# A change to a kernel

A Trainium2 kernel in raw Bass. Each change is traced through the code before it is run; then its result is given, and at the end why.

## The inputs

From the reference program:

~~~python
kernel_name = 'mk_gnn_resnorm_d1_gnn_r8_da2d11'
~~~

The reference program's inputs, by name, type and shape:

~~~text
x: float32 [6250, 128]
src: int32 [100000]
dst: int32 [100000]
L0_gnn_W_msg_1: float32 [128, 128]
L0_gnn_b_msg_1: float32 [128]
L0_gnn_W_msg_2: float32 [128, 128]
L0_gnn_b_msg_2: float32 [128]
L0_gnn_W_msg_3: float32 [128, 128]
L0_gnn_b_msg_3: float32 [128]
L0_gnn_W_att_1: float32 [256, 1]
L0_gnn_b_att_1: float32 [1]
L0_gnn_W_att_2: float32 [256, 1]
L0_gnn_b_att_2: float32 [1]
L0_gnn_W_att_3: float32 [256, 1]
L0_gnn_b_att_3: float32 [1]
L0_gnn_W_c1: float32 [256, 128]
L0_gnn_b_c1: float32 [128]
L0_gnn_W_c2: float32 [128, 128]
L0_gnn_b_c2: float32 [128]
~~~

## The kernel

This version passes the check below. Parts that the changes do not touch are left out, as marked.

~~~python
import itertools
import math
import numpy as np
import concourse.bass as bass
import concourse.mybir as mybir
from contextlib import ExitStack
P = 128
HEADS = 3
WIN = 48
TILES = 2
GROUP = TILES * P
ROW = P + HEADS
CHUNK = 4
COLS = CHUNK * P
UNIT = 8
DONE = float(1 << 20)
FAR = 64.0
BEYOND = 4096.0
PARTS = 3 * HEADS
CELL = 32
SUMS_AT = 64
FLT_MAX = 3.4028234663852886e38
EPS = 1e-5
DOWN = 2.0 ** 64
HOT = 3
HOT_GROUPS = 94
HOT_WIDTHS = (6, 9, 10)
PAIRS = 4
RING = 8
TWO, THREE = 2, 3
AHEAD = 3
NEAR = 6
HOTS = 4
Q_RING = 6
REGS = 16
class Straight:
    def __init__(self, nc):
        self.nc = nc
    def __enter__(self):
        return self
    def __exit__(self, *_):
        return False
    def sync(self, program):
        program(self.nc.sync)
    def scalar(self, program):
        program(self.nc.scalar)
    def vector(self, program):
        program(self.nc.vector)
    def gpsimd(self, program):
        program(self.nc.gpsimd)
    def tensor(self, program):
        program(self.nc.tensor)
def gnn_program(nc, x, x_t, src, dst, w_first, w_rest, b_rows, table, hot_table, near_table, q_table, out, n_edges):
    f32, bf16, i32 = mybir.dt.float32, mybir.dt.bfloat16, mybir.dt.int32
    ALU, ACT, AX = mybir.AluOpType, mybir.ActivationFunctionType, mybir.AxisListType.X
# ... lines 56 to 70 left out
    def blocks_of(c):
        return min(CHUNK, n_blocks - c * CHUNK)
    def width_of(g):
        if g < n_hot:
            return HOT_WIDTHS[g // CELL]
        share = min(1.0, (g // CELL + 1) * CELL / n_groups)
        mean = 2 * GROUP * n_nodes / n_edges * share
        return min(WIN, 4 * -(-int(mean + 12 * share + 2 + 3.99) // 4))
    COUNT_STEPS = -(-n_hot // PAIRS)
    HOT_AT = COUNT_STEPS + 2
    LONG = COUNT_STEPS
# ... lines 82 to 90 left out
    def nodes_of(c):
        return min(COLS, n_nodes - c * COLS)
    def block_nodes(i):
        return min(P, n_nodes - i * P)
    def tile_edges(g, h):
        return min(P, n_edges - g * GROUP - h * P)
    ctx = ExitStack()
    with ctx:
        def sb(name, shape, dt=f32):
            return ctx.enter_context(nc.sbuf_tensor(name, shape, dt))
        def sem(name):
            return ctx.enter_context(nc.semaphore(name))
# ... lines 103 to 137 left out
        FIN = max(6 * COLS, THREE * n_hot_w)
# ... lines 139 to 151 left out
        HOT_RING = PAIRS * TILES
# ... lines 153 to 186 left out
        WORK = 7536
        work = sb("work", [P, WORK])
        def area(at, *dims):
            n = 1
            for d in dims:
                n *= d
            view = work[:, at:at + n]
            if len(dims) == 2:
                view = view.rearrange("p (a b) -> p a b", a=dims[0])
            if len(dims) == 3:
                view = view.rearrange("p (a b c) -> p a b c", a=dims[0], b=dims[1])
            if len(dims) == 4:
                view = view.rearrange("p (a b c d) -> p a b c d", a=dims[0], b=dims[1], c=dims[2])
            return view, at + n
        bank = [ctx.enter_context(nc.psum_tensor(f"bank{i}", [P, 512], f32)) for i in range(8)]
# ... lines 202 to 204 left out
        T_RING = 5
# ... lines 206 to 217 left out
        COUNT_PIECES = 20
# ... lines 219 to 244 left out
        SPLIT_STEPS = 5
        def split_parts(dve, chain, blocks):
            value = per_node[:, blocks, 0:HEADS]
            for j in range(3):
                part = parts[:, blocks, j * HEADS:(j + 1) * HEADS]
                chain(dve.tensor_copy(part, value))
                if j < 2:
                    chain(dve.tensor_tensor(part_rest[:, blocks, :], value, part, ALU.subtract))
                    value = part_rest[:, blocks, :]
        def store_parts(sp):
            by_lane = q_table.rearrange("(p i) q -> p i q", i=n_blocks + 1)
            sp.wait_ge(s_split, SPLIT_STEPS * n_chunks)
            sp.dma_start(by_lane[0:P, :, :], parts[:, :, :]).then_inc(s_qt, 16)
            sp.dma_start(by_lane[P:P + WIN, 0:n_blocks, :], parts[0:WIN, 1:n_blocks + 1, :]).then_inc(s_qt, 16)
        DIST_STEPS = 4
        def node_distances(dve, chain, step, ends):
            if step == 0:
                chain(dve.tensor_reduce(win_col[:, :], dst_left[:, :, :], AX, ALU.min))
            elif step == 1:
                chain(dve.tensor_tensor(win_col[:, :], win_col[:, :], ends, ALU.min))
            elif step == 2:
                chain(dve.tensor_tensor(dist[:, :, :], dst_left[:, :, :],
                                        win_col[:, :].unsqueeze(2).to_broadcast([P, n_rows, GROUP]), ALU.subtract))
            else:
                chain(dve.tensor_scalar_min(dist_near[:, :, :], dist[:, :, :], FAR))
        def store_distances(sp, made, stored):
            sp.wait_ge(made, DIST_STEPS)
            sp.dma_start(near_table[:].rearrange("(r p e) -> p r e", r=n_rows, e=GROUP),
                         dist_near[:, :, :]).then_inc(stored, 16)
        def chained(eng, s):
            count = [0]
            def chain(instruction):
                count[0] += 1
                instruction.then_inc(s, 1)
                eng.wait_ge(s, count[0])
            return chain
        def column(v):
            return v.rearrange("(p o) -> p o", o=1)
        with Straight(nc) as block:
            @block.sync
            def _(sp):
                def load_x(c):
                    n = nodes_of(c)
                    if c >= T_RING:
                        sp.wait_ge(s_l3, c - T_RING + 1)
                    sp.dma_start(x_ring[:, c % T_RING, 0:n], x_t[:, c * COLS:c * COLS + n]).then_inc(s_x[c], 16)
                def store_rows(c):
                    n = nodes_of(c)
                    sp.wait_ge(s_row, c + 1)
                    if n == COLS:
                        to = table[c * COLS:(c + 1) * COLS, :].rearrange("(i p) f -> p i f", p=P)
                        of = rows[:, c % THREE, :, :]
                    else:
                        to, of = table[c * COLS:n_nodes, :], rows[0:n, c % THREE, 0, :]
                    sp.dma_start(to, of).then_inc(s_tab[c % THREE], 16)
# ... lines 300 to 363 left out
                def splits_at(s):
                    if s < n_chunks - 1:
                        return range(max(s - 2, 0), max(s - 1, 0))
                    return {n_chunks - 1: [], n_chunks: [n_chunks - 3, n_chunks - 2],
                            n_chunks + 1: [n_chunks - 1]}[s]
# ... lines 369 to 464 left out
                            pe.matmul(bank[L3_BANK + c % 2][0:m, i * P:(i + 1) * P],
                                      h2[:, c % 2, i * P:i * P + m], w3[:, :], start=True, stop=True)
                            last = pe.matmul(bank[LOGIT_BANK + c % 2][0:m, i * 6:(i + 1) * 6],
                                             x_ring[:, c % T_RING, i * P:i * P + m], w_logit[:, :],
                                             start=True, stop=True)
                        last.then_inc(s_l3, 1)
        gath, at = area(0, RING * CHUNK, ROW)
        short_most = max(len(u) * TILES * width_of(g) for u in again_order for g in u)
        n_wt = HEADS * max(THREE * short_most, TWO * columns_most)
        wt, at = area(at, 1, n_wt)
        mask, at = area(at, THREE, columns_most)
        logit, at = area(at, TWO, UNIT * HEADS)
        expo, at = area(at, TWO, UNIT * HEADS)
        a_col, at = area(at, THREE, UNIT, HEADS + 1)
        upper, on = side[SUMS_AT:SUMS_AT + WIN, :], n_win
        gap = upper[:, on:on + COLS // 2].bitcast(bf16)
        on += COLS // 2
        hot = upper[:, on:on + HOTS * COLS // 2].bitcast(bf16)
        on += HOTS * COLS // 2
        n_q = Q_RING * UNIT // TILES * PARTS // 2
        q_win = upper[:, on:on + n_q].bitcast(bf16).rearrange("p (j q) -> p j q", j=Q_RING)
        assert on + n_q == upper_words
        most = max(HOT_WIDTHS)
        start_hot, at = area(at, (hot_nodes + most) // 2)
        start_hot = start_hot.bitcast(bf16)
        tally_rows, at = area(at, most * (HEADS + 1) // 2)
        tally_rows = tally_rows.bitcast(bf16).rearrange("p (j k) -> p j k", k=HEADS + 1)
        at_free = at
        hit = logits_or_x[:, 0:n_rows * GROUP].rearrange("p (r e) -> p r e", e=GROUP)
        assert n_rows * GROUP <= HEADS * hot_nodes
        BLOCKS = 4
        hot_block, at = area(at, BLOCKS, 1 + ROW)
        assert at <= WORK
        LOGITS_BANK, SUM_BANKS, MASK_BANK, EXP_BANK, SIDE_BANKS = 1, (0, 2), 3, 4, (5, 6, 7)
        assert HOT * P <= HEADS * P and (HEADS + 1) * P <= 512
        LEFT_STEPS, LEFT_PE, LEFT_END = (0, 15, 16, 17), 18, 19
        assert LEFT_END < HOT_AT - 4 and LEFT_PE * PAIRS < n_hot
        COUNT_BANKS = SIDE_BANKS + (EXP_BANK,)
        FOUR = len(COUNT_BANKS)
        LEFT_FREE = (LEFT_PE + 1) * PAIRS - FOUR + 1
        LEFT_NEXT = (LEFT_PE + 1) * PAIRS
        LEFT_BANK = COUNT_BANKS[LEFT_NEXT % FOUR]
        hot_end = HOT_AT + n_blocks + 2
        HOT_ADDED = 3
        INDEX_STEPS = 5 + len(range(0, n_hot, CELL))
        edges = [0, CELL, SUMS_AT, n_hot]
        assert HOT_WIDTHS[0] <= HOT_WIDTHS[1] <= HOT_WIDTHS[2] and SUMS_AT == 2 * CELL
        tally_parts = [(slice(0, n_hot), d) for d in range(HOT_WIDTHS[0])]
        tally_parts += [(slice(a, b), d) for j, (a, b) in enumerate(zip(edges, edges[1:]))
                        for d in range(HOT_WIDTHS[0], HOT_WIDTHS[j])]
        assert LEFT_STEPS[0] + len(tally_parts) < LEFT_STEPS[1]
        sizes = [CHUNK] * (n_blocks // CHUNK - 1)
        rest = n_blocks - sum(sizes) - 1
        sizes += [rest - rest // 2, rest // 2, 1]
        finals = [(sum(sizes[:c]), nb) for c, nb in enumerate(sizes)]
        FINAL_EVERY, FINAL_STEPS = (4, 3), 8
        LAST, LAST_FROM = len(finals) - 1, 2
        A, B, C = LAST - 3, LAST - 2, LAST - 1
        assert finals[LAST][1] == 1 and finals[B][1] <= LAST_FROM and finals[C][1] <= LAST_FROM
        def expected_end(c):
            share = math.sqrt(min(1.0, sum(finals[c]) * P / n_nodes))
            most = share * n_edges + 6 * math.sqrt(share * (1 - share) * n_edges)
            return min(len(first_order) - 1, sum(u[-1] < int(most / GROUP) for u in first_order))
        U = len(first_order)
        final_at = []
        for c in range(A):
            at_least = final_at[-1] + FINAL_EVERY[c % 2] if final_at else hot_end + HOT_ADDED
            final_at.append(max(at_least, expected_end(c) + 2))
        final_at += [expected_end(A) + 1, expected_end(B) + 1]
        assert final_at[A - 1] + 3 <= final_at[A] == U - 9 and final_at[B] == U - 5 and expected_end(C) <= U - 3
        ready = [at - 2 for at in final_at[:A]] + [expected_end(A), expected_end(B), expected_end(C), U - 1]
        final_tail = {
            U - 4: [(B, 1), (A, 5)],
            U - 3: [(B, 2), (A, 6)],
            U - 2: [(B, 3), (A, 7)],
            U - 1: [(C, 0), (B, 4), (LAST, 0), (LAST, 1), (C, 1), (LAST, 2), (C, 2), (B, 5), (LAST, 3), (C, 3),
                    (LAST, 4), (LAST, 5), (C, 4), (B, 6), (C, 5), (LAST, 6), (C, 6), (LAST, 7), (B, 7), (C, 7)],
        }
        LATE_AT = U - 20
        assert hot_end < LATE_AT
        def first_slot(c):
            return LAST_FROM if c == LAST else 0
        def line(c):
            return 2 if c == LAST else c % 2
        def user(c, n):
            return c - n if c < LAST else c - 2 * n
        def of(sems, c):
            return sems[int(c == LAST)]
        def rank(c):
            return c if c < LAST else 0
        def ahead(c):
            return range(c) if c < LAST else range(0)
        def least_node(i):
            return max([0] + [sum(finals[c]) * P for c in range(len(finals)) if ready[c] < i])
        node_limits = [0] * n_groups
        for i, u in enumerate(first_order):
            for g in u:
                node_limits[g] = least_node(i)
        limit_runs = [(a, len(list(run))) for a, run in itertools.groupby(node_limits)]
        limit = work[0:1, at_free:at_free + n_groups]
        s_first = sem("s_first")
        s_prep = sem("s_prep")
        s_capped = sem("s_capped")
        s_ptr = sem("s_ptr")
        s_left = sem("s_left")
        s_least = sem("s_least")
        s_gath = [sem(f"s_gath{j}") for j in range(RING)]
        s_fill = sem("s_fill")
        s_nt = sem("s_nt")
        s_near = [sem(f"s_near{j}") for j in range(NEAR)]
        s_qw = [sem(f"s_qw{j}") for j in range(Q_RING)]
        s_gap = sem("s_gap")
        s_hot = sem("s_hot")
        s_eq = sem("s_eq")
        s_q = sem("s_q")
        s_qs = sem("s_qs")
        s_lg = sem("s_lg")
        s_exp = sem("s_exp")
        s_a = sem("s_a")
        s_mask = sem("s_mask")
        s_mcopy = sem("s_mcopy")
        s_wt = sem("s_wt")
        s_ix = sem("s_ix")
        s_oh = sem("s_oh")
        s_lod = sem("s_lod")
        s_lo = sem("s_lo")
        s_ct = sem("s_ct")
        s_cadd = sem("s_cadd")
        s_ones = sem("s_ones")
        s_hl = sem("s_hl")
        s_hb = [sem(f"s_hb{j}") for j in range(BLOCKS)]
        s_hr = sem("s_hr")
        s_he = sem("s_he")
        s_hw = sem("s_hw")
        s_hm = sem("s_hm")
        s_hd = sem("s_hd")
        s_tally = sem("s_tally")
        s_hc = sem("s_hc")
        s_hp = sem("s_hp")
        s_ha = sem("s_ha")
        s_sum = sem("s_sum")
        s_acc = sem("s_acc")
        s_fxl = sem("s_fxl")
        s_xl = sem("s_xl")
        s_xf = [sem(f"s_xf{j}") for j in range(3)]
        s_xg = [sem(f"s_xg{j}") for j in range(3)]
        s_ft = [sem(f"s_ft{j}") for j in range(TWO)]
        s_fs = [sem(f"s_fs{j}") for j in range(TWO)]
        s_fu = [sem(f"s_fu{j}") for j in range(TWO)]
        s_fk = [sem(f"s_fk{j}") for j in range(TWO)]
        s_fv = [sem(f"s_fv{j}") for j in range(TWO)]
        s_fr = [sem(f"s_fr{j}") for j in range(TWO)]
        s_fh = [sem(f"s_fh{j}") for j in range(TWO)]
        s_f2 = [sem(f"s_f2{j}") for j in range(TWO)]
        s_fx = sem("s_fx")
        s_fy = [sem(f"s_fy{j}") for j in range(TWO)]
        s_fd = [sem(f"s_fd{j}") for j in range(TWO)]
        s_fi = [sem(f"s_fi{j}") for j in range(TWO)]
        s_fn = [sem(f"s_fn{j}") for j in range(TWO)]
        s_fo = [sem(f"s_fo{j}") for j in range(3)]
        s_last = sem("s_last")
        def final_banks(c):
            return (EXP_BANK, EXP_BANK, LOGITS_BANK) if c == LAST else SIDE_BANKS
        def turned_bank(c):
            return MASK_BANK if c == LAST else SIDE_BANKS[0]
        def halves(c):
            return [range(a, min(a + 2, finals[c][1])) for a in range(0, finals[c][1], 2)]
        def halves_to(c, half):
            return sum(len(halves(d)) for d in ahead(c)) + half + 1
        ADDED = HEADS - 1
        def scaled_to(c, half):
            return sum(ADDED * finals[d][1] for d in ahead(c)) + ADDED * sum(len(b) for b in halves(c)[:half + 1])
        def all_scaled(c):
            return scaled_to(c, len(halves(c)) - 1)
        def rows_of_final(c, ring, of):
            b, nb = finals[c]
            at = first_slot(c)
            whole = min(nb, n_nodes // P - b)
            pieces = []
            if whole > 0:
                pieces.append((ring[:, c % 2, at:at + whole, :],
                               of[b * P:(b + whole) * P, :].rearrange("(i p) f -> p i f", p=P)))
            if whole < nb:
                left = n_nodes - (b + whole) * P
                pieces.append((ring[0:left, c % 2, at + whole, :], of[(b + whole) * P:n_nodes, :]))
            return pieces
        x_late = hot_logit[:, :, :].rearrange("p a d -> p (a d)").rearrange("p (i f) -> p i f", f=P)
        late_at = [sum(finals[d][1] for d in range(B, c)) for c in range(B, LAST + 1)]
        n_late = sum(finals[c][1] for c in range(B, LAST + 1))
        assert n_late * P <= TWO * hot_nodes
        def x_of(c):
            nb = finals[c][1]
            if c >= B:
                return x_late[:, late_at[c - B]:late_at[c - B] + nb, :]
            return x_fin[:, c % 2, first_slot(c):first_slot(c) + nb, :]
        def late_bias(dve):
            dve.wait_ge(s_wu, 32)
            dve.wait_ge(s_xl, 32)
            here = x_late[:, 0:n_late, :]
            dve.tensor_tensor(here, here, bc2_all[:, :].unsqueeze(1).to_broadcast([P, n_late, P]),
                              ALU.add).then_inc(s_fxl, 1)
        def pieces_to(c):
            return sum(len(rows_of_final(d, x_fin, x)) for d in range(c + 1) if line(d) == line(c))
        def final_pe(pe, c, step, summed):
            b, nb = finals[c]
            at = first_slot(c)
            FIRST_BANK, SECOND_BANK, THIRD_BANK = final_banks(c)
            if step == 0:
                if c == 0:
                    pe.wait_ge(s_wu, 32)
                if summed is not None:
                    if c == 0:
                        pe.wait_ge(s_ha, 2 * HOT)
                    pe.wait_ge(s_acc, summed)
                if 1 <= c < LAST:
                    pe.wait_ge(of(s_fv, c), all_scaled(c - 1))
                for i in range(nb):
                    last = pe.transpose(bank[turned_bank(c)][:, i * 4:(i + 1) * 4],
                                        sums_all[:, (b + i) * P:(b + i + 1) * P],
                                        ident[SUMS_AT:SUMS_AT + 4, SUMS_AT:SUMS_AT + 4])
                last.then_inc(of(s_ft, c), 1)
            elif step in (1, 2) and step <= len(halves(c)):
                half = step - 1
                if half >= 1:
                    pe.wait_ge(of(s_fv, c), scaled_to(c, half - 1))
                elif c < LAST:
                    pe.wait_ge(of(s_fs, c), 3 * c + 1)
                for i in halves(c)[half]:
                    to = bank[(FIRST_BANK, SECOND_BANK)[i % 2]]
                    nodes = slice((b + i) * P, (b + i + 1) * P)
                    for k in range(HEADS):
                        last = pe.matmul(to[:, k * P:(k + 1) * P], acc[:, k, nodes], wc1[:, 1, :],
                                         start=True, stop=True)
                last.then_inc(of(s_fu, c), 1)
            elif step == 3:
                if 1 <= c < LAST:
                    pe.wait_ge(of(s_fy, c), FINAL_Y * (c - 1) + 1)
                pe.wait_ge(s_xg[line(c)], 16 * (c // 2 + 1 if c < LAST else 1))
                pe.matmul(bank[THIRD_BANK][:, 0:nb * P], wc1[:, 0, :], x_cols[:, c % 2, at * P:(at + nb) * P],
                          start=True, stop=False)
                pe.wait_ge(of(s_fv, c), all_scaled(c))
                for i in range(nb):
                    last = pe.matmul(bank[THIRD_BANK][:, i * P:(i + 1) * P], v_fin[:, at + i, :], ident[:, :],
                                     start=False, stop=i == nb - 1)
                last.then_inc(of(s_fr, c), 1)
            elif step == 4:
                pe.wait_ge(of(s_fh, c), rank(c) + 1)
                for i in range(nb):
                    last = pe.matmul(bank[THIRD_BANK][:, i * P:(i + 1) * P],
                                     hidden[:, (at + i) * P:(at + i + 1) * P], wc2[:, :], start=True, stop=True)
                last.then_inc(of(s_f2, c), 1)
        FINAL_Y, FINAL_FIT = 3, 5
        def final_act(act, c, step):
            nb, two, at = finals[c][1], c % 2, first_slot(c)
            mine = slice(at, at + nb)
            FIRST_BANK, SECOND_BANK, THIRD_BANK = final_banks(c)
            if step in (2, 3) and step - 1 <= len(halves(c)):
                half = step - 2
                act.wait_ge(of(s_fu, c), halves_to(c, half))
                if half == 0:
                    act.wait_ge(of(s_fs, c), 3 * (rank(c) + 1))
                    if c >= 1:
                        act.wait_ge(s_fr[0], user(c, 1) + 1)
                for i in halves(c)[half]:
                    act.activation(v_fin[:, at + i, :], bank[(FIRST_BANK, SECOND_BANK)[i % 2]][:, 0:P], ACT.Copy,
                                   scale=scale[:, two, at + i, 0:1]).then_inc(of(s_fk, c), 1)
            elif step == 4:
                if c == 0:
                    act.wait_ge(s_wu, 32)
                act.wait_ge(of(s_fr, c), rank(c) + 1)
                if c >= 1:
                    act.wait_ge(s_f2[0], user(c, 1) + 1)
                act.activation(hidden[:, at * P:(at + nb) * P], bank[THIRD_BANK][:, 0:nb * P], ACT.Relu,
                               bias=bc1[:, 0:1]).then_inc(of(s_fh, c), 1)
            elif step == 6:
                act.wait_ge(of(s_fy, c), FINAL_Y * (rank(c) + 1))
                act.activation(spread[:, two, mine], moments[:, two, mine, 1], ACT.Ln,
                               bias=eps_col[:, 0:1], scale=1.0 / DOWN).then_inc(of(s_fd, c), 1)
                act.wait_ge(of(s_fd, c), 2 * rank(c) + 1)
                act.activation(spread[:, two, mine], spread[:, two, mine], ACT.Exp,
                               bias=down_col[:, 0:1], scale=-0.5).then_inc(of(s_fd, c), 1)
            elif step == 7:
                act.wait_ge(of(s_fi, c), FINAL_FIT * (rank(c) + 1))
                for i in range(nb):
                    last = act.activation(y_fin[:, two, at + i, :], y_fin[:, two, at + i, :], ACT.Identity,
                                          bias=shift[:, two, at + i:at + i + 1],
                                          scale=spread[:, two, at + i:at + i + 1])
                last.then_inc(of(s_fn, c), 1)
        def final_dve(dve, c, step):
            nb, two, at = finals[c][1], c % 2, first_slot(c)
            mine = slice(at, at + nb)
            FIRST_BANK, SECOND_BANK, THIRD_BANK = final_banks(c)
            if step == 1:
                if c == 0:
                    dve.wait_ge(s_wu, 32)
                dve.wait_ge(of(s_ft, c), rank(c) + 1)
                if 1 <= c < LAST:
                    dve.wait_ge(of(s_fv, c), all_scaled(c - 1))
                sums = node_sums[:, two, mine, :]
                dve.tensor_scalar_max(sums, bank[turned_bank(c)][:, 0:nb * 4].rearrange(
                    "p (i j) -> p i j", j=4), 1.0).then_inc(of(s_fs, c), 1)
# ... lines 766 to 768 left out
                dve.scalar_tensor_tensor(scale[:, two, mine, :], sums[:, :, 0:HEADS], 1.0 / HEADS,
                                         sums[:, :, HEADS:HEADS + 1].to_broadcast([P, nb, HEADS]),
                                         ALU.mult, ALU.mult).then_inc(of(s_fs, c), 1)
            elif step in (2, 3) and step - 1 <= len(halves(c)):
                half = step - 2
                blocks = halves(c)[half]
# ... lines 775 to 777 left out
                for k in range(1, HEADS):
                    if k >= 2:
                        dve.wait_ge(of(s_fv, c), done + (k - 1) * len(blocks))
                    for i in blocks:
                        dve.scalar_tensor_tensor(v_fin[:, at + i, :],
                                                 bank[(FIRST_BANK, SECOND_BANK)[i % 2]][:, k * P:(k + 1) * P],
                                                 scale[:, two, at + i, k:k + 1], v_fin[:, at + i, :],
                                                 ALU.mult, ALU.add).then_inc(of(s_fv, c), 1)
            elif step == 4 and c < B:
                here = x_of(c)
                dve.wait_ge(s_xf[line(c)], 16 * pieces_to(c))
                dve.tensor_tensor(here, here, bc2_all[:, :].unsqueeze(1).to_broadcast([P, nb, P]),
                                  ALU.add).then_inc(s_fx, 1)
            elif step == 5:
                dve.wait_ge(of(s_f2, c), rank(c) + 1)
                if c < B:
                    dve.wait_ge(s_fx, c + 1)
                else:
                    dve.wait_ge(s_fxl, 1)
                if c >= 2:
# ... lines 798 to 807 left out
                last.then_inc(of(s_fy, c), 1)
            elif step == 6:
                dve.wait_ge(of(s_fd, c), 2 * (rank(c) + 1))
                near, fit, done = spread[:, two, mine], refine[:, mine], FINAL_FIT * rank(c)
# ... lines 812 to 822 left out
        def final_sp(sp):
            def load(c):
                if c >= 2:
                    sp.wait_ge(s_fy[0], FINAL_Y * user(c, 2) + 1)
                    sp.wait_ge(s_fr[0], user(c, 2) + 1)
                if c < B:
                    for to, of_x in rows_of_final(c, x_fin, x):
                        sp.dma_start(to, of_x).then_inc(s_xf[line(c)], 16)
                b, nb = finals[c]
                at, n = first_slot(c) * P, min(nb * P, n_nodes - b * P)
                sp.dma_start(x_cols[:, c % 2, at:at + n], x_t[:, b * P:b * P + n]).then_inc(s_xg[line(c)], 16)
            def load_late():
                b = finals[B][0]
                whole = n_nodes // P - b
                left = n_nodes - (b + whole) * P
                assert whole == n_late - 1
                sp.dma_start(x_late[:, 0:whole, :], x[b * P:(b + whole) * P, :].rearrange(
                    "(i p) f -> p i f", p=P)).then_inc(s_xl, 16)
                sp.dma_start(x_late[0:left, whole, :], x[(b + whole) * P:n_nodes, :]).then_inc(s_xl, 16)
            def load_behind(c):
                for d in [c + 2] + [LAST] * (c + 2 == B):
                    if d < LAST or c + 2 == B:
                        load(d)
            def store(c):
                sp.wait_ge(of(s_fn, c), rank(c) + 1)
                for of_y, to in rows_of_final(c, y_fin, out):
                    sp.dma_start(to, of_y).then_inc(s_fo[line(c)], 16)
            def stored():
                for j in range(3):
                    sp.wait_ge(s_fo[j], 16 * pieces_to(max(c for c in range(len(finals)) if line(c) == j)))
            return load, load_late, load_behind, store, stored
        def edge_pass(first):
            order = first_order if first else again_order
            n_units = len(order)
            places = [2 if first and i < LONG else 1 for i in range(n_units)]
            place = [sum(places[:i]) for i in range(n_units)]
            def taken(i, ring):
                return sum(at < place[i] + places[i] - ring for at in place) - 1
            def uses(i, ring):
                return sum(place[n] % ring == place[i] % ring for n in range(i + 1))
            def groups_to(i):
                return sum(len(u) for u in order[:i + 1])
            def n_tiles(i):
                return len(order[i]) * TILES
            def width(i):
                return width_of(order[i][0])
            n_long = sum(n > 1 for n in places)
            assert all(n > 1 for n in places[:n_long])
            def wt_of(i):
                at = i % TWO * HEADS * columns_most if i < n_long else i % THREE * HEADS * short_most
                return wt[:, 0, at:at + n_tiles(i) * HEADS * width(i)].rearrange("p (t q) -> p t q", t=n_tiles(i))
            def wt_user(i):
                return i - TWO if i < n_long else max(i - THREE, n_long - 1 if i < n_long + THREE else 0)
            def hot_of(i):
                at = place[i] % HOTS * COLS
                return hot[0:WIN, at:at + len(order[i]) * GROUP]
            def mask_of(i):
                return mask[:, i % THREE, 0:n_tiles(i) * width(i)].rearrange("p (t w) -> p t w", t=n_tiles(i))
            def rows_of(i):
                at = place[i] % RING * CHUNK
                return gath[:, at:at + n_tiles(i), :]
            def tiles_at(i, h):
                return max(0, min(CHUNK, n_tiles(i) - h * CHUNK))
            def rows_landed(eng, i):
                for h in range(places[i]):
                    slot = (place[i] + h) % RING
                    eng.wait_ge(s_gath[slot], 16 * sum(tiles_at(n, k) for n in range(i + 1) for k in range(places[n])
                                                       if (place[n] + k) % RING == slot))
            def near_of(i):
                at = place[i] % NEAR * COLS
                return near[:, at:at + len(order[i]) * GROUP]
            def near_landed(eng, i):
                eng.wait_ge(s_near[place[i] % NEAR], 16 * uses(i, NEAR))
            def q_landed(eng, i):
                eng.wait_ge(s_qw[i % Q_RING], 16 * sum(len(order[n]) for n in range(i % Q_RING, i + 1, Q_RING)))
            def final_steps(i):
                if not first:
                    return []
                if i in final_tail:
                    return final_tail[i]
                here = [(c, i - at) for c, at in enumerate(final_at) if 0 <= i - at < FINAL_STEPS]
                return [e for e in here if e[1] == 1] + [e for e in here if e[1] != 1]
            n_steps = n_units
            def by_dve(i):
                return first and HOT_AT <= i - AHEAD < HOT_AT + n_blocks
            def made_by(i, dve):
                return sum(-(-n_tiles(n) // CHUNK) for n in range(i) if by_dve(n) == dve)
            def distances_made(eng, step):
                eng.wait_ge(s_dist if first else s_prep, step)
            def prepared(eng, step):
                eng.wait_ge(s_prep, step if first else step + DIST_STEPS)
            def near_used(eng, i):
                if by_dve(i):
                    eng.wait_ge(s_eq, made_by(i + 1, True))
                else:
                    eng.wait_ge(s_gap, made_by(i + 1, False))
            def one_hot_ready(eng, i):
                if by_dve(i):
                    eng.wait_ge(s_eq, made_by(i + 1, True))
                else:
                    eng.wait_ge(s_hot, made_by(i + 1, False))
            def window_registers(eng, end=n_groups, most=lambda g: n_nodes):
                regs = {}
                def window(g):
                    if g not in regs:
                        n = min(REGS - g % REGS, end - g)
                        fresh = [eng.alloc_register(f"win{first}_{g + j}") for j in range(n)]
                        eng.load(fresh, win_row[0:1, g:g + n])
                        for j in range(n):
                            regs[g + j] = eng.snap(fresh[j], donate=True, min_val=0, max_val=most(g + j))
                    return regs.pop(g)
                return window
            with Straight(nc) if first else nc.Block() as block:
# ... lines 936 to 954 left out
                def _(sp):
                    def load_near(i):
                        n = len(order[i]) * GROUP
                        if taken(i, NEAR) >= 0:
                            near_used(sp, taken(i, NEAR))
                        at = order[i][0] * GROUP
                        sp.dma_start(near_of(i), near_table[at:at + n].partition_broadcast(WIN)).then_inc(
                            s_near[place[i] % NEAR], 16)
                    window = window_registers(sp)
                    def load_q(i):
                        if i >= Q_RING:
                            sp.wait_ge(s_q, i - Q_RING + 1)
                        for j, g in enumerate(order[i]):
                            node = window(g)
                            row = (node % P) * (n_blocks + 1) + node // P
                            sp.dma_start(q_win[0:WIN, i % Q_RING, j * PARTS:(j + 1) * PARTS],
                                         q_table[bass.ds(row, WIN, step=n_blocks + 1), :]).then_inc(s_qw[i % Q_RING], 16)
                    def load_block(b):
                        if b >= BLOCKS:
                            sp.wait_ge(s_hm, b - BLOCKS + 1)
                        m = block_nodes(b)
                        if b == 0:
                            sp.wait_ge(s_ones, 1)
                            for j in range(THREE):
                                sp.wait_ge(s_tab[j], 16 * len(range(j, n_chunks, THREE)))
                        sp.dma_start(hot_block[0:m, b % BLOCKS, 1:1 + ROW],
                                     table[b * P:b * P + m, :]).then_inc(s_hb[b % BLOCKS], 16)
                    load, load_late, load_behind, store, stored = final_sp(sp)
                    if not first:
                        store_distances(sp, s_prep, s_nt)
                    sp.wait_ge(s_nt1 if first else s_nt, 16)
                    full = sum(at + n <= NEAR for at, n in zip(place, places))
                    for i in range(full):
# ... lines 988 to 995 left out
                    HOT_STORES = HOT_AT // 2
# ... lines 997 to 1030 left out
                def _(pe):
                    even = bank[SIDE_BANKS[0]]
                    distances_made(pe, 2)
                    for r in range(n_rows):
# ... lines 1035 to 1043 left out
                    def edge_q(i):
                        q_landed(pe, i)
                        one_hot_ready(pe, i)
                        if i >= 1:
                            pe.wait_ge(s_qs, i)
                        for t in range(n_tiles(i)):
                            last = pe.matmul(bank[LOGITS_BANK][:, t * PARTS:(t + 1) * PARTS],
                                             hot_of(i)[:, t * P:(t + 1) * P],
                                             q_win[0:WIN, i % Q_RING, t // TILES * PARTS:(t // TILES + 1) * PARTS],
                                             start=True, stop=True)
                        last.then_inc(s_q, 1)
                    def add_edges(i):
                        sums, rows_here, w = bank[SUM_BANKS[i % TWO]], rows_of(i), width(i)
                        pe.wait_ge(s_wt, i + 1)
                        if i >= TWO:
# ... lines 1059 to 1085 left out
                    def hot_edges(b):
                        m = block_nodes(b)
                        rows_here = hot_block[0:m, b % BLOCKS, 0:1 + P]
                        if b == 0:
                            pe.wait_ge(s_cadd, n_hot)
                            for h in range(HOT):
                                pe.matmul(bank[SIDE_BANKS[h]][:, 0:HEADS * (P + 1)], zero_col[:, 0:1].to_broadcast([P, P]),
                                          zero_col[:, 0:1].to_broadcast([P, HEADS * (P + 1)]), start=True, stop=False)
                        pe.wait_ge(s_hb[b % BLOCKS], 16 * (b // BLOCKS + 1))
                        pe.wait_ge(s_hw, HEADS * (b + 1))
                        for h in range(HOT):
                            for k in range(HEADS):
                                last = pe.matmul(bank[SIDE_BANKS[h]][:, k * (P + 1):(k + 1) * (P + 1)],
                                                 hot_wt[0:m, b % THREE, k, h * P:(h + 1) * P], rows_here,
                                                 start=False, stop=b == n_blocks - 1 and k == HEADS - 1)
                        last.then_inc(s_hm, 1)
                    def turn_hot():
                        pe.wait_ge(s_hd, 2)
                        for h in range(HOT):
                            pe.wait_ge(s_hc, h + 1)
                            to = bank[SIDE_BANKS[h]]
                            for k in range(HEADS):
                                pe.transpose(to[:, k * P:(k + 1) * P], hot_out[:, h, k, 1:1 + P], ident[:, :])
# ... lines 1109 to 1137 left out
                def _(act):
                    def hot_logits(b, k):
                        m = block_nodes(b)
                        if b == 0:
                            act.wait_ge(s_hl, 16 * (HEADS * HOT + 1))
                            act.wait_ge(s_cadd, n_hot)
                        act.wait_ge(s_hb[b % BLOCKS], 16 * (b // BLOCKS + 1))
                        n = HEADS * b + k
                        if n >= TWO:
                            act.wait_ge(s_he, n - TWO + 1)
                        act.activation(hot_logit[0:m, n % TWO, :], hot_ld[0:m, k, :], ACT.Relu,
                                       bias=hot_block[0:m, b % BLOCKS, 1 + P + k:2 + P + k]).then_inc(s_hr, 1)
                    def hot_exp(b, k):
                        m, n = block_nodes(b), HEADS * b + k
                        act.wait_ge(s_hr, n + 1)
                        if n >= 1:
                            act.wait_ge(s_hw, n)
                        act.activation(bank[EXP_BANK][0:m, 0:hot_nodes], hot_logit[0:m, n % TWO, :],
                                       ACT.Exp).then_inc(s_he, 1)
# ... lines 1157 to 1173 left out
                    def exps(i):
                        n = n_tiles(i) * HEADS
                        act.wait_ge(s_lg, i + 1)
                        if i >= TWO:
                            act.wait_ge(s_a, i - TWO + 1)
                        act.activation(expo[:, i % TWO, 0:n], logit[:, i % TWO, 0:n], ACT.Exp).then_inc(s_exp, 1)
# ... lines 1180 to 1196 left out
                    def tally(n):
                        cell, d = tally_parts[n]
                        if n == 0:
                            act.wait_ge(s_left, 1)
                            act.wait_ge(s_hd, 1)
                        else:
                            act.wait_ge(s_tally, 2 * n)
                        act.activation(same[cell, :], hit[cell, 0, :], ACT.Abs, bias=columns[cell, d:d + 1],
                                       scale=-1.0).then_inc(s_tally, 1)
                        act.wait_ge(s_tally, 2 * n + 1)
                        act.activation(same[cell, :], same[cell, :], ACT.Relu, bias=one_col[cell, 0:1], scale=-1.0,
                                       accum_out=tally_sum[cell, d:d + 1]).then_inc(s_tally, 1)
                    def mask_copy(i):
                        act.wait_ge(s_mask, i + 1)
                        if i >= 1:
                            act.wait_ge(s_wt, i)
                        n = n_tiles(i) * width(i)
                        act.copy(bank[MASK_BANK][:, 0:n], mask_of(i).rearrange("p t w -> p (t w)")).then_inc(s_mcopy, 1)
                    mask_copy(0)
                    for i in range(AHEAD):
# ... lines 1217 to 1244 left out
                def _(dve):
# ... lines 1246 to 1251 left out
                    dve.wait_ge(s_ptr, 1)
                    chain(dve.tensor_copy(win_row[0:1, :], bank[SIDE_BANKS[0]][0:1, 0:n_win]))
                    dve.memset(a_col[:, :, :, HEADS:HEADS + 1], 1.0).then_inc(s_fill, 1)
                    for h in range(TILES):
                        dve.wait_ge(s_ptr, 2 + h)
                        chain(dve.tensor_copy(dst_t[:, :, h], bank[h][:, 0:n_groups]))
                    if first:
# ... lines 1259 to 1262 left out
                        chain(last)
                        chain(dve.tensor_tensor(limit[0:1, :], bank[SIDE_BANKS[0]][0:1, 0:n_groups], limit[0:1, :],
                                                ALU.is_lt))
                        chain(dve.tensor_reduce(late[:, :], limit[0:1, :], AX, ALU.max))
# ... lines 1267 to 1285 left out
                    def one_hots(step):
                        for g in range(step * PAIRS, min((step + 1) * PAIRS, n_hot)):
                            n = width_of(g) * n_blocks
                            if g >= PAIRS:
                                dve.wait_ge(s_ct, (g - PAIRS + 1) * TILES)
                            for h in range(TILES):
                                t = g * TILES + h
                                dve.tensor_scalar(hot_comb[:, t % HOT_RING, 0:n], iota16[:, 0:n],
                                                  comb_t[:, g, h:h + 1], None, ALU.is_equal).then_inc(s_oh, 1)
                    def add_counts(step):
                        if step == 0:
                            dve.wait_ge(s_zero, zeroed)
                        for g in range(step * PAIRS, min((step + 1) * PAIRS, n_hot)):
                            w = width_of(g)
                            start = hot_window(g)
                            dve.wait_ge(s_ct, (g + 1) * TILES)
                            if g >= 1:
                                dve.wait_ge(s_cadd, g)
                            here = counts[:, :, bass.ds(start, w)]
                            dve.tensor_tensor(here, here, bank[COUNT_BANKS[g % FOUR]][:, 0:w * n_blocks].rearrange(
                                "p (b d) -> p b d", d=w), ALU.add).then_inc(s_cadd, 1)
                    def tally_hot():
                        dve.memset(tally_sum[:, :], 0.0)
                        dve.memset(tally_rows[:, :, :], 0.0)
                        dve.memset(start_hot[:, 0:most], 0.0)
                        dve.tensor_scalar(start_hot[0:n_hot, most:most + hot_nodes], iota16[0:n_hot, 0:hot_nodes],
                                          win_col[0:n_hot, 0:1], None, ALU.is_equal).then_inc(s_hd, 1)
                    def tally_done():
                        dve.wait_ge(s_hd, 1)
                        dve.wait_ge(s_tally, 2 * len(tally_parts))
                        dve.tensor_copy(tally_rows[0:n_hot, :, HEADS], tally_sum[0:n_hot, :]).then_inc(s_hd, 1)
                    def hot_weights(b, k):
                        m, n = block_nodes(b), HEADS * b + k
                        dve.wait_ge(s_he, n + 1)
                        if b >= THREE:
                            dve.wait_ge(s_hm, b - THREE + 1)
                        dve.scalar_tensor_tensor(hot_wt[0:m, b % THREE, k, :], bank[EXP_BANK][0:m, 0:hot_nodes],
                                                 FLT_MAX, counts[0:m, b, :], ALU.min, ALU.mult).then_inc(s_hw, 1)
                    def copy_hot():
                        dve.wait_ge(s_hm, n_blocks)
                        for h in range(HOT):
                            dve.tensor_copy(hot_out[:, h, :, :], bank[SIDE_BANKS[h]][:, 0:HEADS * (P + 1)].rearrange(
                                "p (k f) -> p k f", k=HEADS)).then_inc(s_hc, 1)
                    def add_hot(done):
                        dve.wait_ge(s_acc, done)
                        for h in range(HOT):
                            nodes = slice(h * P, (h + 1) * P)
                            dve.wait_ge(s_hp, h + 1)
                            of = bank[SIDE_BANKS[h]]
                            dve.tensor_tensor(acc[:, 0:HEADS, nodes], acc[:, 0:HEADS, nodes],
                                              of[:, 0:HEADS * P].rearrange("p (k d) -> p k d", k=HEADS),
# ... lines 1337 to 1341 left out
                    def one_hot(i):
                        if taken(i, HOTS) >= 0:
                            dve.wait_ge(s_q, taken(i, HOTS) + 1)
                        near_landed(dve, i)
                        dve.tensor_scalar(hot_of(i), near_of(i), less_col[0:WIN, 0:1], 0.0, ALU.add, ALU.is_equal).then_inc(s_eq, 1)
                    def left(step):
# ... lines 1348 to 1350 left out
                        if step == 0:
                            last = dve.tensor_tensor(hit[:, :, :], dst_left[:, :, :],
                                                     win_col[:, :].unsqueeze(2).to_broadcast([P, n_rows, GROUP]),
                                                     ALU.subtract)
                        elif step == 1:
                            last = dve.tensor_tensor(hit[:, :, :], hit[:, :, :],
                                                     wide[:, :].unsqueeze(2).to_broadcast([P, n_rows, GROUP]),
                                                     ALU.is_lt)
                        elif step == 2:
                            last = dve.scalar_tensor_tensor(dst_left[:, :, :], hit[:, :, :], DONE, dst_left[:, :, :],
                                                            ALU.mult, ALU.add)
                        else:
                            last = dve.tensor_reduce(least[:, :], dst_left[:, :, :].rearrange("p r e -> p (r e)"),
                                                     AX, ALU.min)
                        last.then_inc(s_left, 1)
                    def another_pass():
                        dve.wait_ge(s_least, 1)
                        dve.tensor_reduce(least_all[:, :], bank[LEFT_BANK][0:1, 0:P], AX,
                                          ALU.min).then_inc(s_left, 1)
                        dve.wait_ge(s_left, len(LEFT_STEPS) + 1)
                        if first:
                            dve.scalar_tensor_tensor(more[:, :], least_all[:, :], DONE, late[:, :],
                                                     ALU.is_lt, ALU.max).then_inc(s_left, 1)
                        else:
                            dve.tensor_scalar(more[:, :], least_all[:, :], DONE, None, ALU.is_lt).then_inc(s_left, 1)
                    window = window_registers(dve)
                    def masks(i):
                        u = order[i]
                        if i >= THREE:
                            dve.wait_ge(s_sum, groups_to(i - THREE))
                        n, w = n_tiles(i), width(i)
                        at = dst_t[:, u[0]:u[-1] + 1, :].rearrange("p g h -> p (g h)")
                        dve.tensor_tensor(mask_of(i),
                                          columns[:, 0:w].unsqueeze(1).to_broadcast([P, n, w]),
                                          at.unsqueeze(2).to_broadcast([P, n, w]),
                                          ALU.is_equal).then_inc(s_mask, 1)
                    def logits_of(i):
                        n = n_tiles(i)
                        mine = logit[:, i % TWO, 0:n * HEADS].rearrange("p (t k) -> p t k", k=HEADS)
                        dve.wait_ge(s_q, i + 1)
                        dve.tensor_reduce(mine, bank[LOGITS_BANK][:, 0:n * PARTS].rearrange(
                            "p (t j k) -> p t k j", j=3, k=HEADS), AX, ALU.add).then_inc(s_qs, 1)
                        rows_landed(dve, i)
                        dve.wait_ge(s_qs, i + 1)
                        dve.tensor_tensor(mine, mine, rows_of(i)[:, 0:n, P:ROW], ALU.add).then_inc(s_lg, 1)
                    def weights(i):
# ... lines 1397 to 1405 left out
                        dve.tensor_tensor(wt_of(i).rearrange("p t (k w) -> p t k w", w=w),
                                          bank[MASK_BANK][:, 0:n * w].rearrange("p (t w) -> p t w", t=n).unsqueeze(
                                              2).to_broadcast([P, n, HEADS, w]),
                                          a_col[:, i % THREE, 0:n, 0:HEADS].unsqueeze(3).to_broadcast(
                                              [P, n, HEADS, w]), ALU.mult).then_inc(s_wt, 1)
                    def add_sums(i):
# ... lines 1412 to 1415 left out
                        for j, g in enumerate(order[i]):
                            start = window(g)
                            done = groups_to(i) - len(order[i]) + j
                            if done >= 1:
                                dve.wait_ge(s_acc, done)
                            sums, at = bank[SUM_BANKS[i % TWO]], j * (HEADS + 1) * w
                            here = acc[:, :, bass.ds(start, w)]
                            dve.tensor_tensor(here, here, sums[:, at:at + (HEADS + 1) * w].rearrange(
# ... lines 1424 to 1470 left out
        def more_known(eng):
            eng.wait_ge(s_left, len(LEFT_STEPS) + 2)
        def branch(finish=None):
            nc.regs_load(more_reg, more[0:1, 0:1])
            if finish:
                finish()
            nc.br_cmp(more_reg, 0, on_true="pass_end", on_false="pass_again", comp_op="IS_EQ",
                      engines=mybir.ALL_ENGINES)
# ... lines 1479 to 1489 left out
                def _(pe):
                    for c in range(len(finals)):
                        for step in range(FINAL_STEPS):
                            final_pe(pe, c, step, None)
                @block.scalar
                def _(act):
                    for c in range(len(finals)):
                        for step in range(FINAL_STEPS):
                            final_act(act, c, step)
                @block.vector
                def _(dve):
                    late_bias(dve)
                    for c in range(len(finals)):
                        for step in range(FINAL_STEPS):
                            final_dve(dve, c, step)
                @block.sync
                def _(sp):
                    load, load_late, load_behind, store, stored = final_sp(sp)
                    load_late()
                    for c in range(2):
                        load(c)
                    for c in range(len(finals)):
                        load_behind(c)
                        store(c)
                    stored()
            branch()
        nc.switch_bb("pass_end")
_INS = ["x", "src", "dst",
# ... lines 1518 to 1542 left out
def kernel(**inputs):
# ... lines 1544 to 1547 left out
    for name, v in laid_out({name: np.asarray(inputs[name]) for name in _INS}).items():
        arrays[f"in_{name}"] = np.ascontiguousarray(v)
        a[name] = nc.dram_tensor(f"in_{name}", v.shape, mybir.dt.from_np(v.dtype), kind="ExternalInput").ap()
    n, d = inputs["x"].shape
    table = nc.dram_tensor("message_table", (n, ROW), mybir.dt.float32, kind="Internal").ap()
    hot_table = nc.dram_tensor("hot_logits", (HEADS * HOT * P,), mybir.dt.float32, kind="Internal").ap()
    n_near = -(-inputs["src"].shape[0] // (GROUP * P)) * GROUP * P
    near_table = nc.dram_tensor("near_nodes", (n_near,), mybir.dt.bfloat16, kind="Internal").ap()
    q_table = nc.dram_tensor("logit_parts", ((P + WIN) * (-(-n // P) + 1), PARTS), mybir.dt.bfloat16, kind="Internal").ap()
    out = nc.dram_tensor("out", (n, d), mybir.dt.float32, kind="ExternalOutput").ap()
# ... lines 1558 to 1562 left out
~~~

## The check

Each version is built for the chip and then run in the instruction-level simulator with its race detector on. The run must end, and the outputs must be finite and agree with the reference within bounds. A version can fail by a data race, a semaphore race, a deadlock, NaN or inf, wrong values, a read of memory that it has not written, or a refusal by the build. The simulator fills memory that was never written with NaN and refuses most reads of bytes that still belong to an earlier tile.

## Change 1, to the kernel above

~~~diff
--- before.py
+++ after.py
@@ -537,8 +537,8 @@
             U - 4: [(B, 1), (A, 5)],
             U - 3: [(B, 2), (A, 6)],
             U - 2: [(B, 3), (A, 7)],
-            U - 1: [(C, 0), (B, 4), (LAST, 0), (LAST, 1), (C, 1), (LAST, 2), (C, 2), (B, 5), (LAST, 3), (C, 3),
-                    (LAST, 4), (LAST, 5), (C, 4), (B, 6), (C, 5), (LAST, 6), (C, 6), (LAST, 7), (B, 7), (C, 7)],
+            U - 1: [(C, 0), (C, 1), (B, 4), (LAST, 0), (LAST, 1), (B, 5), (C, 2), (LAST, 2), (C, 3), (LAST, 3),
+                    (C, 4), (LAST, 4), (B, 6), (C, 5), (LAST, 5), (C, 6), (LAST, 6), (C, 7), (LAST, 7), (B, 7)],
         }
         LATE_AT = U - 20
         assert hot_end < LATE_AT
@@ -626,7 +626,7 @@
         def final_banks(c):
             return (EXP_BANK, EXP_BANK, LOGITS_BANK) if c == LAST else SIDE_BANKS
         def turned_bank(c):
-            return MASK_BANK if c == LAST else SIDE_BANKS[0]
+            return {LAST: MASK_BANK, C: SUM_BANKS[U % TWO]}.get(c, SIDE_BANKS[0])
         def halves(c):
             return [range(a, min(a + 2, finals[c][1])) for a in range(0, finals[c][1], 2)]
         def halves_to(c, half):
@@ -687,7 +687,7 @@
                 half = step - 1
                 if half >= 1:
                     pe.wait_ge(of(s_fv, c), scaled_to(c, half - 1))
-                elif c < LAST:
+                elif c < C:
                     pe.wait_ge(of(s_fs, c), 3 * c + 1)
                 for i in halves(c)[half]:
                     to = bank[(FIRST_BANK, SECOND_BANK)[i % 2]]
~~~

### Trace

1. Hunk 1 reorders the `U - 1` list: (C,1) moves before (B,4), (B,5) before (C,2), C before LAST in most pairs, (B,7) last. Hunk 2 puts C's turned sums in `bank[SUM_BANKS[U % TWO]]`, bank 0 or 2, instead of bank 5. Hunk 3 drops C's `pe.wait_ge(of(s_fs, c), 3 * c + 1)` before step 1. No shape or allocation changes.

2. Does the dropped wait expose bank 5? Formerly C's four-column transposes stood in bank 5, and the wait kept step 1's matmuls off them until DVE's `tensor_scalar_max`. They now stand in bank 0 or 2, while step 1 writes banks 5 and 6. B's earlier users of 5 and 6 remain: C step 0 still executes `pe.wait_ge(of(s_fv, c), all_scaled(c - 1))`, which counts every DVE accumulation of B. ACT's reads for B fill the `v_fin` that those accumulations update; the DVE wait on `s_fk` is in left-out lines. The removed wait protected only the bank that moved.

3. Does C still read its scale late enough? ACT step 2 keeps `act.wait_ge(of(s_fs, c), 3 * (rank(c) + 1))`, and `s_fu` covers the matmuls. The PE wait was not the only consumer guard.

4. Is the new bank free? Unit U-1 uses `SUM_BANKS[(U - 1) % 2]`, so C takes unit U-2's bank, whose reader is `add_sums(U - 2)`. For U = 100 the last unit is 99, in bank 2; unit 98 and C share bank 0. Step 0 waits `pe.wait_ge(s_acc, summed)`. Safety needs `summed` to reach groups_to(U-2), or another edge. `ready[C]` is `expected_end(C)`, at most U-3, so a summed taken from `ready` would not suffice by itself. The caller is left out. LAST step 0 needs the sums of U-1, which places this list after `add_edges(U - 1)`; that starts with `pe.wait_ge(s_wt, i + 1)`. If DVE issues `add_sums(U - 2)` before `weights(U - 1)`, the value U may cover it by the FIFO. That order is also left out, so the question stays open.

5. Same bank, later use: DVE C step 1 waits `s_ft`. No first-pass unit follows U-1. In the closing block the program runs c by c with summed None, after the edge pass; nothing there refills bank 0 or 2.

6. Deadlock on PE: C0, C1, B4, L0, L1, L2, C3, L3, C4, L4; C2 is empty because `finals[C][1] <= LAST_FROM` gives one half. DVE: C1, L1, B5, C2, L2, B6, C5, L5, C6, L6. ACT: B4, C2, L2, C4, L4, B6, C6, L6, C7, L7, B7. DVE B5 needs PE B4, which needs ACT B4; all precede any dependent. PE C3 needs B5's first `s_fy` and C2's `s_fv`; ACT C4 needs C3; ACT L4 needs L3, fed by DVE L2. ACT B6 follows L4, and DVE B6 follows L2. No cycle appears in the printed waits.

7. Do shared counters still mean B before C? `s_fu`, `s_fv`, `s_f2`, `s_fh`, `s_fy`, `s_fd`, `s_fi` all receive B before C. `s_fn[0]` does not: ACT now runs C7 before B7. `store(B)` waits `rank(c) + 1` = B+1, which C7's increment meets. If SP stores B before C, it may read `y_fin` of B early.

8. SP's calls are left out. If they follow `final_steps`, SP's order becomes C, LAST, B. `store(C)` then waits C+1 = B+2, which needs both increments, and B's later store is covered. The closing block runs c in order on ACT and SP, so there B7 again precedes C7.

9. Slots: B and LAST share parity, but LAST starts at slot 2 and B fills at most slots 0 and 1. `hidden` for C waits `s_f2[0]` of B, and `v_fin` waits `s_fr[0]` of B. `refine[:, mine]` is shared by B and C, with B6 before C6 in DVE's list and DVE's waits on `s_fi` in left-out lines. Banks 3, 4 and 1 stay with LAST, apart from C's.

10. Legality: the transposes still write fp32 to PSUM, and DVE takes one PSUM input. Nothing new for the build.

11. The riskiest new access is C's transpose into unit U-2's sum bank, closed only by `pe.wait_ge(s_acc, summed)` if summed covers U-2, or by DVE order ahead of `s_wt`. Next is `store(B)` on `s_fn[0]`, closed by `store(C)`'s larger threshold if SP follows the list. No printed line proves a fault, so a pass is forecast narrowly; failing that, a data race.

Verdict before the run: it passes the check (chance of passing: 57 in 100).

### Result

The version failed with a data race.

~~~text
PsumBankConflict: PSUM bank conflict (core 0): DVE READ(bank0) and the earlier PE WRITE(bank0) both use PSUM bank 0, partitions 0-31, and nothing orders them: the earlier instruction is PE instruction #2883 and engine DVE is only synchronized with PE instructions through #2874.
Prior Instruction I-11094 :  PE Matmult out=[dt.float32@bank0_set+4:[[512, 128], [1, 4]]] in=[dt.float32@ident_set+8256:[[128, 4], [1, 4]], dt.float32@acc_set+1638752:[[25216, 4], [1, 128]]] start_tensor_calc=True stop_tensor_calc=True is_transpose=True tile_size=(32, 128) tile_position=(64, 0)  update:S[s_ft0]++1
Current Instruction I-19662 : DVE TensorTensor out=[dt.float32@acc_set:R[DVE_tmp_19665][[25216, 128], [6304, 4], [1, 48]]] in=[dt.float32@acc_set:R[DVE_tmp_19665][[25216, 128], [6304, 4], [1, 48]], dt.float32@bank0_set:[[512, 128], [1, 192]]] op=AluOpType.add  update:S[s_acc]++1
~~~

## Trying a fix

Step 4 found it: C's transpose into bank 0 (PE #2883, +4, `s_ft0`) meets a DVE `s_acc` addition reading its first 192 columns, likely `add_sums(U - 2)`. `summed` falls short; C's step 0 must await every group through U-2, because DVE's knowledge ends at #2874.

~~~diff
--- before.py
+++ after.py
@@ -676,4 +676,6 @@
                     if c == 0:
                         pe.wait_ge(s_ha, 2 * HOT)
+                    if c == C:
+                        summed = max(summed, sum(len(u) for u in first_order[:U - 1]))
                     pe.wait_ge(s_acc, summed)
                 if 1 <= c < LAST:
~~~

The larger count makes C's transposes follow every DVE read of unit U-2's bank, and LAST needs a still larger count on the same queue. A deadlock would need DVE to reach C's step 1 before `add_sums(U - 2)`, which is unlikely. The main doubt is a fault hidden so far: `store(B)` may be met by C's step 7 on `s_fn[0]` if SP does not follow the list. Chance of passing: 79 in 100.

The patched version passed the check.

The pass supports the added count: C's transposes now follow every addition through U-2; the version was not run on a chip. This cures the fault and keeps all three hunks. PE gives up overlapping C's start, and what queues behind it, with those additions.

"because DVE's knowledge ends at #2874" misreads the message: that denies only a read after the write; the patch orders the write after the read. Naming `add_sums(U - 2)`, LAST's larger count and the deadlock estimate rest on left-out lines. Hunk 3 was not run alone.

## Why change 1 failed

The rule is that a PSUM bank and quadrant that another engine reads may be rewritten only once its last reader is known to have finished. For unit sums C's step 0 waits only on `s_acc`, and `ready` gives C `expected_end(C)`, at most U - 3; its `s_fv` wait concerns B. The caller that computes `summed` is left out, but the patch's `max` changes the program only where `summed` was below the groups through U - 2, and with it the version passes. Before the change the turned sums stood in `SIDE_BANKS[0]`, where no unit sums stand and `all_scaled(c - 1)` covers B.

Results on a chip could be wrong (not run): the transposes fill columns 0 to 7, which the addition reads, so an early write corrupts sums. The Trainium skill's PSUM page adds that overlapping TensorE and VectorE accesses to one bank and quadrant raise an error and spoil data.

The trace in hindsight. Step 4 reached the right bank and reader, even that a `summed` from `ready` "would not suffice", then left the question open because DVE might issue `add_sums(U - 2)` before `weights(U - 1)`. Step 11 turned that into a narrow pass. The printed evidence leaned the other way: `least_node` sets a limit on the nodes of later units, not on a sum bank. The message refutes the possible `s_wt` cover.

Step 6 lists L2 among PE's steps, but `finals[LAST][1] == 1` gives LAST one half, so PE's step 2 is empty for LAST as it is for C; its finding of no cycle does not depend on this. Step 7's hazard was not reported: the patched version keeps C7 before B7 and passes, which agrees with step 8's supposition about SP but does not show the left-out calls.

To carry over. When a change moves a result into a PSUM bank that another stage rotates through, check that the writer's wait covers that bank's last reader; a wait sized for the data dependency may stop earlier.
